# A change to a kernel

A Trainium2 kernel in Tile for eight cores. Each change is traced through the code before it is run; then its result is given, and at the end why.

## The inputs

From the reference program:

~~~python
kernel_name = 'mk_flamingo_gated_d1_seqx_r2_3557a7'
~~~

The reference program's inputs, by name, type and shape, before any split over the cores:

~~~text
x: bfloat16 [16, 512, 512]
ctx_1024: bfloat16 [16, 512, 512]
g_xattn: bfloat16 [1]
g_ffn: bfloat16 [1]
L0_xattn_Wq: bfloat16 [512, 1024]
L0_xattn_Wk: bfloat16 [512, 1024]
L0_xattn_Wv: bfloat16 [512, 1024]
L0_xattn_Wo: bfloat16 [1024, 512]
L0_ffn_W_r: bfloat16 [512, 512]
L0_ffn_W_k: bfloat16 [512, 512]
L0_ffn_W_v: bfloat16 [512, 512]
L0_ffn_mu_r: bfloat16 [512]
L0_ffn_mu_k: bfloat16 [512]
~~~

## The kernel

This version passes the check below.

~~~python
from concourse import mybir
import concourse.bass as bass
from concourse.libnrt import PhysicalAddress, get_dma_mask_from_physical, logical_to_physical_core_id
F32 = mybir.dt.float32
BF = mybir.dt.bfloat16
I32 = mybir.dt.int32
AF = mybir.ActivationFunctionType
ALU = mybir.AluOpType
B = 2
S = 512
D = 512
H = 16
NP = 8
VW = 66
EPS = 1e-5
CLAMP = 60.0
def input_shard_spec():
    ax = ("core_a", "core_b", "hbm")
    return {"x": (ax, None, None), "ctx_1024": (ax, None, None)}
def kernel(tc, ins, outs):
    nc = tc.nc
    out = outs[0]
    x_d, c_d = ins["x"], ins["ctx_1024"]
    groups = [list(range(8))]
    with (
        tc.sbuf_pool(name="const", bufs=1) as cst,
        tc.sbuf_pool(name="work", bufs=2) as wk,
        tc.sbuf_pool(name="recv", bufs=1) as rp,
        tc.psum_pool(name="ps_s", bufs=2) as ps_s,
        tc.psum_pool(name="ps_m", bufs=2) as ps_m,
        tc.psum_pool(name="ps_o", bufs=1) as ps_o,
        tc.psum_pool(name="ps_t", bufs=1) as ps_t,
    ):
        x_sb = [cst.tile([128, 4, D], BF, name=f"x{b}") for b in range(B)]
        c_sb = [wk.tile([128, 4, D], BF, name="raw", bufs=3) for b in range(B)]
        wq = cst.tile([128, 4, 1024], BF, name="wq")
        wk_ = cst.tile([128, 4, 1024], BF, name="wk_")
        wv = cst.tile([128, 4, 1024], BF, name="wv")
        wo = cst.tile([128, 8, D], BF, name="wo")
        wfrT = cst.tile([128, 4, D], BF, name="wfrT")
        wfkT = cst.tile([128, 4, D], BF, name="wfkT")
        wfvT = cst.tile([128, 4, D], BF, name="wfvT")
        def load_act(dst, src, b, lo=0, hi=4):
            nc.sync.dma_start(out=dst[:, lo:hi, :],
                              in_=src[b].rearrange("(t p) d -> p t d", p=128)[:, lo:hi, :])
        def load_w(dst, name, lo=None, hi=None):
            src = ins[name].rearrange("(c p) n -> p c n", p=128)
            if lo is None:
                nc.sync.dma_start(out=dst[:], in_=src)
            else:
                nc.sync.dma_start(out=dst[:, :, lo:hi], in_=src[:, :, lo:hi])
        load_act(c_sb[0], c_d, 0, 0, 2)
        load_act(c_sb[0], c_d, 0, 2, 4)
        load_act(x_sb[0], x_d, 0)
        load_w(wk_, "L0_xattn_Wk", 0, 512)
        load_w(wq, "L0_xattn_Wq", 0, 512)
        load_w(wv, "L0_xattn_Wv", 0, 512)
        load_w(wk_, "L0_xattn_Wk", 512, 1024)
        load_w(wq, "L0_xattn_Wq", 512, 1024)
        load_w(wv, "L0_xattn_Wv", 512, 1024)
        mu = cst.tile([128, 2, 4], BF, name="mu")
        g_raw = cst.tile([128, 2], BF, name="g_raw")
        wfk = wk.tile([128, 4, D], BF, name="raw", bufs=3)
        load_w(wfk, "L0_ffn_W_k")
        load_act(c_sb[1], c_d, 1)
        load_act(x_sb[1], x_d, 1)
        load_w(wo, "L0_xattn_Wo")
        nc.sync.dma_start(out=mu[:, 0, :], in_=ins["L0_ffn_mu_r"].rearrange("(c p) -> p c", p=128))
        nc.sync.dma_start(out=mu[:, 1, :], in_=ins["L0_ffn_mu_k"].rearrange("(c p) -> p c", p=128))
        nc.sync.dma_start(out=g_raw[:, 0:1], in_=ins["g_xattn"][:].partition_broadcast(128))
        nc.sync.dma_start(out=g_raw[:, 1:2], in_=ins["g_ffn"][:].partition_broadcast(128))
        wfr = wk.tile([128, 4, D], BF, name="raw", bufs=3)
        load_w(wfr, "L0_ffn_W_r")
        wfv = wk.tile([128, 4, D], BF, name="raw", bufs=3)
        load_w(wfv, "L0_ffn_W_v")
        ident = cst.tile([128, 128], BF, name="ident")
        nc.gpsimd.memset(ident[:], 1.0)
        nc.gpsimd.affine_select(ident[:], ident[:], [[-1, 128]], ALU.is_equal, 0.0,
                                base=0, channel_multiplier=1)
        vaug = [cst.tile([128, 4, H, VW], BF, name=f"vaug{b}") for b in range(B)]
        nc.gpsimd.memset(vaug[0][:, :, :, 64:66], 1.0)
        band = cst.tile([128, 2, 384], BF, name="band")
        nc.gpsimd.memset(band[:], 8.0 * CLAMP)
        for lo, sgn in ((0, -1), (256, 1)):
            blk = band[:, :, lo:lo + 128]
            nc.gpsimd.affine_select(blk, blk, [[0, 2], [sgn, 128]], ALU.is_ge, -16384.0,
                                    base=0, channel_multiplier=-sgn)
        nc.gpsimd.memset(vaug[1][:, :, :, 64:66], 1.0)
        every = [rp.tile([128, 7, D], BF, name=f"every{i}") for i in range(4)]
        for e in every:
            nc.gpsimd.memset(e[:].rearrange("p r d -> p (r d)").bitcast(F32), 0.0)
        muf = cst.tile([128, 2, 4], F32, name="muf")
        mub = cst.tile([128, 4, 128], BF, name="mub")
        gt = cst.tile([128, 2], F32, name="gt")
        rcs = cst.tile([128, 32, 4], F32, name="rcs")
        def small_consts():
            nc.vector.tensor_copy(muf[:], mu[:])
            nc.gpsimd.tensor_copy(mub[:], mu[:, 1, :].unsqueeze(2).to_broadcast([128, 4, 128]))
            nc.scalar.activation(gt[:], g_raw[:], AF.Tanh)
            nc.vector.tensor_scalar(gt[:, 1:2], gt[:, 1:2], 0.5, None, ALU.mult)
        def rstd_of(var, n):
            v = wk.tile([128, n], F32, name=f"nv{n}")
            nc.vector.tensor_scalar(v[:], var, EPS, None, ALU.add)
            y = wk.tile([128, n], F32, name=f"ny{n}", bufs=4)
            yi = y[:].bitcast(I32)
            nc.vector.tensor_scalar(yi, v[:].bitcast(I32), 1, None, ALU.logical_shift_right)
            nc.vector.tensor_scalar(yi, yi, -1.0, float(0x5F3759DF), ALU.mult, ALU.add)
            q = wk.tile([128, n], F32, name=f"nq{n}")
            for _ in range(2):
                if n == 1:
                    nc.vector.scalar_tensor_tensor(q[:], y[:], y[:], v[:], ALU.mult, ALU.mult)
                else:
                    nc.vector.tensor_tensor(q[:], y[:], y[:], ALU.mult)
                    nc.vector.tensor_tensor(q[:], q[:], v[:], ALU.mult)
                nc.vector.tensor_scalar(q[:], q[:], -0.5, 1.5, ALU.mult, ALU.add)
                nc.vector.tensor_tensor(y[:], y[:], q[:], ALU.mult)
            return y
        def transpose_block(dst, src, on_act=False):
            pt = ps_t.tile([128, 1024], BF, name="pt")
            for c in range(4):
                nc.tensor.transpose(pt[:, c * 128:(c + 1) * 128], src[:, c * 128:(c + 1) * 128], ident[:])
            res = pt[:, 0:512].rearrange("p (c t) -> p c t", c=4)
            if on_act:
                nc.scalar.activation(dst, res, AF.Copy)
            else:
                nc.vector.tensor_copy(dst, res)
        def stats(mv, src):
            st = wk.tile([128, 6], F32, name="st")
            nc.vector.bn_stats(st[:], src)
            nc.vector.bn_aggr(mv, st[:])
        cT = [None] * B
        xnT = [None] * B
        def prep_c(b, ts, on_act):
            if cT[b] is None:
                cT[b] = wk.tile([128, 4, S], BF, name="cT")
            for t in ts:
                transpose_block(cT[b][:, :, t * 128:(t + 1) * 128], c_sb[b][:, t, :], on_act)
        mv4 = {}
        def prep_x_stats(b):
            mv = wk.tile([128, 4, 2], F32, name="mv4")
            for t in range(4):
                stats(mv[:, t, :], x_sb[b][:, t, :])
            mv4[b] = (mv, rstd_of(mv[:, :, 1], 4))
        def prep_x(b, ts):
            if xnT[b] is None:
                xnT[b] = wk.tile([128, 4, S], BF, name="xnT")
            mv, rs = mv4[b]
            for t in ts:
                xn = wk.tile([128, D], BF, name="xn", bufs=2)
                nc.vector.tensor_scalar(xn[:], x_sb[b][:, t, :], mv[:, t, 0:1], rs[:, t:t + 1],
                                        ALU.subtract, ALU.mult)
                transpose_block(xnT[b][:, :, t * 128:(t + 1) * 128], xn[:], on_act=t % 2 == 1)
        def transpose_weight(raw, dst):
            for t in range(4):
                transpose_block(dst[:, :, t * 128:(t + 1) * 128], raw[:, t, :], on_act=t % 2 == 1)
        def proj_v(b, t, n):
            pm = ps_m.tile([128, 512], F32, name="pm")
            for c in range(4):
                nc.tensor.matmul(pm[:], lhsT=cT[b][:, c, t * 128:(t + 1) * 128],
                                 rhs=wv[:, c, n * 512:(n + 1) * 512], start=c == 0, stop=c == 3)
            nc.scalar.activation(vaug[b][:, t, n * 8:(n + 1) * 8, 0:64],
                                 pm[:].rearrange("p (h d) -> p h d", h=8), AF.Copy)
        kT, qT = {}, {}
        def proj(dst, nm, w, src, b, p):
            pm = ps_m.tile([128, 512], F32, name="pm")
            for c in range(4):
                nc.tensor.matmul(pm[:], lhsT=w[:, c, p * 128:(p + 1) * 128], rhs=src[b][:, c, :],
                                 start=c == 0, stop=c == 3)
            t = wk.tile([128, S], BF, name=nm, bufs=12)
            nc.scalar.activation(t[:], pm[:], AF.Copy)
            dst[b, p] = t
        def proj_k(b, p):
            proj(kT, "kT", wk_, cT, b, p)
        def proj_q(b, p):
            proj(qT, "qT", wq, xnT, b, p)
        def kblocks(i):
            return [j for j in (i - 1, i, i + 1) if 0 <= j < 4]
        def scores(b, i, p):
            js = kblocks(i)
            w = 128 * len(js)
            k, q = kT[b, p], qT[b, p]
            sp = ps_s.tile([128, 2, 512], F32, name="sp")
            for n, j in enumerate(js):
                for h in range(2):
                    nc.tensor.matmul(sp[:, h, n * 128:(n + 1) * 128],
                                     lhsT=k[64 * h:64 * h + 64, j * 128:(j + 1) * 128],
                                     rhs=q[64 * h:64 * h + 64, i * 128:(i + 1) * 128], start=True, stop=True)
            sc = wk.tile([128, 2, 384], F32, name="sc", bufs=3)
            off = 128 if i == 0 else 0
            PT = wk.tile([128, 2, 384], BF, name="PT", bufs=4)
            nc.vector.scalar_tensor_tensor(sc[:, :, 0:w], sp[:, :, 0:w], -8.0 * CLAMP,
                                           band[:, :, off:off + w], ALU.max, ALU.min)
            nc.scalar.activation(PT[:, :, 0:w], sc[:, :, 0:w], AF.Exp, scale=0.125)
            return PT
        ons, pos, ots = {}, {}, {}
        def attend(b, i, p, PT):
            js = kblocks(i)
            r = b * 4 + i
            if p == 0:
                ons[r] = wk.tile([128, 1024], BF, name="on", bufs=2)
            if p % 2 == 0:
                pos[r] = ps_o.tile([128, 4, 65], F32, name="po")
            po = pos[r]
            for h in range(2):
                for n, j in enumerate(js):
                    nc.tensor.matmul(po[:, 2 * (p % 2) + h, :], lhsT=PT[:, h, n * 128:(n + 1) * 128],
                                     rhs=vaug[b][:, j, 2 * p + h, 0:65],
                                     start=n == 0, stop=n == len(js) - 1)
            if p % 2:
                rc = rcs[:, r * 4 + p // 2, :].unsqueeze(2)
                nc.vector.reciprocal(rc, po[:, :, 64:65])
                g = p // 2
                nc.vector.tensor_tensor(ons[r][:, g * 256:(g + 1) * 256].rearrange("p (h d) -> p h d", h=4),
                                        po[:, :, 0:64], rc.to_broadcast([128, 4, 64]), ALU.mult)
            if p in (3, 7):
                if p == 3:
                    ots[r] = wk.tile([128, 8, 128], BF, name="ot", bufs=2)
                transpose_block(ots[r][:, p - 3:p + 1, :], ons[r][:, (p - 3) * 128:(p + 1) * 128])
        x1s = {}
        x2T = {}
        mixed = {}
        def out_proj(b, t):
            r = b * 4 + t
            pm = ps_m.tile([128, 512], F32, name="pm")
            for p in range(NP):
                nc.tensor.matmul(pm[:], lhsT=ots[r][:, p, :], rhs=wo[:, p, :],
                                 start=p == 0, stop=p == NP - 1)
            x1 = wk.tile([128, D], F32, name="x1", bufs=3)
            nc.vector.scalar_tensor_tensor(x1[:], pm[:], gt[:, 0:1], x_sb[b][:, t, :], ALU.mult, ALU.add)
            x1s[r] = x1
            mv = wk.tile([128, 2], F32, name="mv1", bufs=4)
            stats(mv[:], x1[:])
            rs = rstd_of(mv[:, 1:2], 1)
            nb = wk.tile([128, 1], F32, name="nb", bufs=4)
            nc.vector.scalar_tensor_tensor(nb[:], mv[:, 0:1], -1.0, rs[:], ALU.mult, ALU.mult)
            xn = wk.tile([128, D], BF, name="xn", bufs=2)
            nc.scalar.activation(xn[:], x1[:], AF.Identity, bias=nb[:], scale=rs[:])
            return xn
        def turn(b, t, xn):
            r = b * 4 + t
            x2 = wk.tile([128, 4, 130], BF, name="x2T", bufs=3)
            if t == 0:
                nc.gpsimd.memset(x2[:, :, 0:2], 0.0)
            else:
                nc.gpsimd.tensor_copy(x2[:, :, 0:2], x2T[r - 1][:, :, 128:130])
            transpose_block(x2[:, :, 2:130], xn[:], on_act=True)
            x2T[r] = x2
        def mix(b, t):
            r = b * 4 + t
            cur = x2T[r][:, :, 2:130]
            prv = x2T[r][:, :, 1:129]
            df = wk.tile([128, 4, 128], BF, name="df", bufs=2)
            nc.vector.tensor_tensor(df[:], cur, prv, ALU.subtract)
            xr = wk.tile([128, 4, 128], BF, name="xr", bufs=2)
            xk = wk.tile([128, 4, 128], BF, name="xk", bufs=2)
            nc.vector.tensor_tensor(xk[:], df[:], mub[:], ALU.mult)
            nc.vector.tensor_tensor(xk[:], xk[:], prv, ALU.add)
            for c in range(4):
                nc.gpsimd.tensor_scalar(xr[:, c, :], df[:, c, :], muf[:, 0, c:c + 1], None, ALU.mult)
            nc.gpsimd.tensor_tensor(xr[:], xr[:], prv, ALU.add)
            mixed[r] = (xr, xk)
        def ffn_k(b, t):
            xr, xk = mixed[b * 4 + t]
            pk = ps_m.tile([128, 512], F32, name="pm")
            for n in range(4):
                for c in range(4):
                    nc.tensor.matmul(pk[:, n * 128:(n + 1) * 128], lhsT=wfkT[:, c, n * 128:(n + 1) * 128],
                                     rhs=xk[:, c, :], start=c == 0, stop=c == 3)
            ka = wk.tile([128, 512], F32, name="ka", bufs=1)
            nc.scalar.activation(ka[:], pk[:], AF.Relu)
            ks = wk.tile([128, 512], BF, name="ks")
            nc.scalar.activation(ks[:], ka[:], AF.Square)
            return ks
        def ffn_r(b, t):
            xr, xk = mixed[b * 4 + t]
            pr = ps_m.tile([128, 512], F32, name="pm")
            for c in range(4):
                nc.tensor.matmul(pr[:], lhsT=xr[:, c, :], rhs=wfrT[:, c, :], start=c == 0, stop=c == 3)
            sg = wk.tile([128, D], F32, name="sg")
            nc.scalar.activation(sg[:], pr[:], AF.Tanh, scale=0.5)
            return sg
        def ffn_v(b, t, ks, sg):
            pv = ps_m.tile([128, 512], F32, name="pm")
            for c in range(4):
                nc.tensor.matmul(pv[:], lhsT=ks[:, c * 128:(c + 1) * 128], rhs=wfvT[:, c, :], start=c == 0, stop=c == 3)
            nc.vector.scalar_tensor_tensor(sg[:], sg[:], 1.0, pv[:], ALU.add, ALU.mult)
            y = wk.tile([128, D], BF, name="y")
            nc.vector.scalar_tensor_tensor(y[:], sg[:], gt[:, 1:2], x1s[b * 4 + t][:], ALU.mult, ALU.add)
            return y
        outv = out.rearrange("(r b) s d -> b s r d", r=8)
        def gather(cc, b, t, y):
            rows = slice(t * 128, (t + 1) * 128)
            nc.sync.dma_start(out=outv[b, rows, 0, :], in_=y[:])
            for arm in tc.SwitchCoreId([mybir.EngineType.Pool], n=256):
                first = arm.logical - arm.logical % 8
                phys = [logical_to_physical_core_id(first + r, arm.node_id_4, trn_type="TRN2") for r in range(8)]
                masks = [get_dma_mask_from_physical(p, phys[0]) for p in phys]
                r = arm.logical % 8
                if r:
                    to = PhysicalAddress.from_phys(phys[0])
                    cc.remote_dma(every[t][:, r - 1, :], y[:], remote_sem=cc.sems[t], pid=to.pnc,
                                  routing_id=to.rid, dma_engine_mask=masks[r])
                else:
                    if t == 0:
                        cc.wait_entry_barrier(synchronizes=[e[:] for e in every])
                    inc = sum(bin(m).count("1") for m in masks[1:])
                    cc.wait_inc(cc.sems[t], inc, acquire=[every[t][:]])
            nc.sync.dma_start(out=outv[b, rows, 1:8, :], in_=every[t][:])
        def post(b):
            with tc.collective(replica_groups=groups, shared_outs=[e[:] for e in every], sems=4,
                               stream=f"post{b}") as cc:
                for t in range(4):
                    while b * 4 + t not in done:
                        yield False
                    xn = out_proj(b, t)
                    yield True
                    yield True
                    turn(b, t, xn)
                    yield True
                    mix(b, t)
                    yield True
                    ks = ffn_k(b, t)
                    yield True
                    sg = ffn_r(b, t)
                    yield True
                    y = ffn_v(b, t, ks, sg)
                    gather(cc, b, t, y)
                    yield True
        done = set()
        def posts():
            yield from post(0)
            yield from post(1)
        units = [(r // 4, r % 4, p) for r in range(8) for p in range(NP)]
        before = {n: [] for n in range(64)}
        for p in range(NP):
            before[p] += [lambda p=p: proj_k(0, p), lambda p=p: proj_q(0, p)]
        before[2] += [lambda: proj_v(0, 0, 0), lambda: proj_v(0, 1, 0)]
        before[5] += [lambda: proj_v(0, 0, 1), lambda: proj_v(0, 1, 1)]
        before[8] += [small_consts, lambda: transpose_weight(wfk, wfkT)]
        before[9] += [lambda: proj_v(0, 2, 0), lambda: prep_c(1, (0, 1), False)]
        before[10] += [lambda: prep_c(1, (2, 3), False), lambda: prep_x_stats(1)]
        before[11] += [lambda: prep_x(1, (0, 1)), lambda: transpose_weight(wfr, wfrT)]
        before[12] += [lambda: prep_x(1, (2, 3)), lambda: proj_v(0, 2, 1)]
        before[13] += [lambda: transpose_weight(wfv, wfvT)]
        before[15] += [lambda: proj_v(0, 3, 0)]
        before[17] += [lambda: proj_v(0, 3, 1)]
        for p in range(4):
            before[19 + 3 * p] += [lambda p=p: proj_k(1, p)]
            before[20 + 3 * p] += [lambda p=p: proj_q(1, p)]
        for p in range(4, 8):
            before[32 + (p - 4)] += [lambda p=p: proj_k(1, p), lambda p=p: proj_q(1, p)]
        before[30] += [lambda: proj_v(1, 0, 0)]
        before[31] += [lambda: proj_v(1, 1, 0)]
        before[35] += [lambda: proj_v(1, 0, 1)]
        before[36] += [lambda: proj_v(1, 1, 1)]
        before[40] += [lambda: proj_v(1, 2, 0)]
        before[42] += [lambda: proj_v(1, 2, 1)]
        before[46] += [lambda: proj_v(1, 3, 0)]
        before[48] += [lambda: proj_v(1, 3, 1)]
        LA = 2
        prep_c(0, range(4), True)
        prep_x_stats(0)
        prep_x(0, range(4))
        back = posts()
        PTs = {}
        for n in range(64 + LA):
            if n < 64:
                for f in before[n]:
                    f()
                PTs[n] = scores(*units[n])
            m = n - LA
            if m >= 0:
                b, i, p = units[m]
                attend(b, i, p, PTs.pop(m))
                if p == 7:
                    done.add(b * 4 + i)
                next(back, None)
        for _ in back:
            pass
~~~

## The check

Each version is built for the chip and then run in the instruction-level simulator with its race detector on. The run must end, and the outputs must be finite and agree with the reference within bounds. A version can fail by a data race, a semaphore race, a deadlock, NaN or inf, wrong values, a read of memory that it has not written, or a refusal by the build. The simulator fills memory that was never written with NaN and refuses most reads of bytes that still belong to an earlier tile. Tile gives a tile its slot at its first write; tiles of one tag take their slots in the order in which the code first writes them, while other ready work may be reordered; a deadlock over slots is found when the kernel is built.

## Change 1, to the kernel above

~~~diff
--- before.py
+++ after.py
@@ -98,25 +98,21 @@
             nc.gpsimd.tensor_copy(mub[:], mu[:, 1, :].unsqueeze(2).to_broadcast([128, 4, 128]))
             nc.scalar.activation(gt[:], g_raw[:], AF.Tanh)
             nc.vector.tensor_scalar(gt[:, 1:2], gt[:, 1:2], 0.5, None, ALU.mult)
-        def rstd_of(var, n):
+        def rstd_of(eng, var, n):
             v = wk.tile([128, n], F32, name=f"nv{n}")
-            nc.vector.tensor_scalar(v[:], var, EPS, None, ALU.add)
+            eng.tensor_scalar(v[:], var, EPS, None, ALU.add)
             y = wk.tile([128, n], F32, name=f"ny{n}", bufs=4)
             yi = y[:].bitcast(I32)
-            nc.vector.tensor_scalar(yi, v[:].bitcast(I32), 1, None, ALU.logical_shift_right)
-            nc.vector.tensor_scalar(yi, yi, -1.0, float(0x5F3759DF), ALU.mult, ALU.add)
+            eng.tensor_scalar(yi, v[:].bitcast(I32), -0.5, float(0x5F3759DF), ALU.mult, ALU.add)
             q = wk.tile([128, n], F32, name=f"nq{n}")
             for _ in range(2):
-                if n == 1:
-                    nc.vector.scalar_tensor_tensor(q[:], y[:], y[:], v[:], ALU.mult, ALU.mult)
-                else:
-                    nc.vector.tensor_tensor(q[:], y[:], y[:], ALU.mult)
-                    nc.vector.tensor_tensor(q[:], q[:], v[:], ALU.mult)
-                nc.vector.tensor_scalar(q[:], q[:], -0.5, 1.5, ALU.mult, ALU.add)
-                nc.vector.tensor_tensor(y[:], y[:], q[:], ALU.mult)
+                eng.tensor_tensor(q[:], y[:], y[:], ALU.mult)
+                eng.tensor_tensor(q[:], q[:], v[:], ALU.mult)
+                eng.tensor_scalar(q[:], q[:], -0.5, 1.5, ALU.mult, ALU.add)
+                eng.tensor_tensor(y[:], y[:], q[:], ALU.mult)
             return y
         def transpose_block(dst, src, on_act=False):
-            pt = ps_t.tile([128, 1024], BF, name="pt")
+            pt = ps_t.tile([128, 512], BF, name="pt")
             for c in range(4):
                 nc.tensor.transpose(pt[:, c * 128:(c + 1) * 128], src[:, c * 128:(c + 1) * 128], ident[:])
             res = pt[:, 0:512].rearrange("p (c t) -> p c t", c=4)
@@ -136,11 +132,11 @@
             for t in ts:
                 transpose_block(cT[b][:, :, t * 128:(t + 1) * 128], c_sb[b][:, t, :], on_act)
         mv4 = {}
-        def prep_x_stats(b):
+        def prep_x_stats(b, eng):
             mv = wk.tile([128, 4, 2], F32, name="mv4")
             for t in range(4):
                 stats(mv[:, t, :], x_sb[b][:, t, :])
-            mv4[b] = (mv, rstd_of(mv[:, :, 1], 4))
+            mv4[b] = (mv, rstd_of(eng, mv[:, :, 1], 4))
         def prep_x(b, ts):
             if xnT[b] is None:
                 xnT[b] = wk.tile([128, 4, S], BF, name="xnT")
@@ -187,9 +183,12 @@
                                      rhs=q[64 * h:64 * h + 64, i * 128:(i + 1) * 128], start=True, stop=True)
             sc = wk.tile([128, 2, 384], F32, name="sc", bufs=3)
             off = 128 if i == 0 else 0
-            PT = wk.tile([128, 2, 384], BF, name="PT", bufs=4)
             nc.vector.scalar_tensor_tensor(sc[:, :, 0:w], sp[:, :, 0:w], -8.0 * CLAMP,
                                            band[:, :, off:off + w], ALU.max, ALU.min)
+            return sc
+        def expo(b, i, p, sc):
+            w = 128 * len(kblocks(i))
+            PT = wk.tile([128, 2, 384], BF, name="PT", bufs=4)
             nc.scalar.activation(PT[:, :, 0:w], sc[:, :, 0:w], AF.Exp, scale=0.125)
             return PT
         ons, pos, ots = {}, {}, {}
@@ -212,38 +211,49 @@
                 g = p // 2
                 nc.vector.tensor_tensor(ons[r][:, g * 256:(g + 1) * 256].rearrange("p (h d) -> p h d", h=4),
                                         po[:, :, 0:64], rc.to_broadcast([128, 4, 64]), ALU.mult)
-            if p in (3, 7):
-                if p == 3:
-                    ots[r] = wk.tile([128, 8, 128], BF, name="ot", bufs=2)
-                transpose_block(ots[r][:, p - 3:p + 1, :], ons[r][:, (p - 3) * 128:(p + 1) * 128])
+        def flip_on(r, half):
+            if half == 0:
+                ots[r] = wk.tile([128, 8, 128], BF, name="ot", bufs=2)
+            transpose_block(ots[r][:, 4 * half:4 * half + 4, :], ons[r][:, 512 * half:512 * half + 512])
         x1s = {}
         x2T = {}
-        mixed = {}
+        mixed, kss, sgs = {}, {}, {}
         def out_proj(b, t):
             r = b * 4 + t
             pm = ps_m.tile([128, 512], F32, name="pm")
             for p in range(NP):
                 nc.tensor.matmul(pm[:], lhsT=ots[r][:, p, :], rhs=wo[:, p, :],
                                  start=p == 0, stop=p == NP - 1)
+            pms[r] = pm
+        pms, xns = {}, {}
+        def norm2(b, t):
+            r = b * 4 + t
             x1 = wk.tile([128, D], F32, name="x1", bufs=3)
-            nc.vector.scalar_tensor_tensor(x1[:], pm[:], gt[:, 0:1], x_sb[b][:, t, :], ALU.mult, ALU.add)
+            nc.vector.scalar_tensor_tensor(x1[:], pms.pop(r)[:], gt[:, 0:1], x_sb[b][:, t, :], ALU.mult, ALU.add)
             x1s[r] = x1
+            st = wk.tile([128, 6], F32, name="st")
+            nc.vector.bn_stats(st[:], x1[:])
             mv = wk.tile([128, 2], F32, name="mv1", bufs=4)
-            stats(mv[:], x1[:])
-            rs = rstd_of(mv[:, 1:2], 1)
+            nc.vector.bn_aggr(mv[:], st[:])
+            rs = rstd_of(nc.gpsimd, mv[:, 1:2], 1)
             nb = wk.tile([128, 1], F32, name="nb", bufs=4)
-            nc.vector.scalar_tensor_tensor(nb[:], mv[:, 0:1], -1.0, rs[:], ALU.mult, ALU.mult)
+            nc.gpsimd.tensor_tensor(nb[:], mv[:, 0:1], rs[:], ALU.mult)
+            nc.gpsimd.tensor_scalar(nb[:], nb[:], -1.0, None, ALU.mult)
+            xns[r] = (rs, nb)
+        def apply2(b, t):
+            r = b * 4 + t
+            rs, nb = xns[r]
             xn = wk.tile([128, D], BF, name="xn", bufs=2)
-            nc.scalar.activation(xn[:], x1[:], AF.Identity, bias=nb[:], scale=rs[:])
-            return xn
-        def turn(b, t, xn):
+            nc.scalar.activation(xn[:], x1s[r][:], AF.Identity, bias=nb[:], scale=rs[:])
+            xns[r] = xn
+        def turn(b, t):
             r = b * 4 + t
             x2 = wk.tile([128, 4, 130], BF, name="x2T", bufs=3)
             if t == 0:
                 nc.gpsimd.memset(x2[:, :, 0:2], 0.0)
             else:
                 nc.gpsimd.tensor_copy(x2[:, :, 0:2], x2T[r - 1][:, :, 128:130])
-            transpose_block(x2[:, :, 2:130], xn[:], on_act=True)
+            transpose_block(x2[:, :, 2:130], xns.pop(r)[:], on_act=True)
             x2T[r] = x2
         def mix(b, t):
             r = b * 4 + t
@@ -270,7 +280,7 @@
             nc.scalar.activation(ka[:], pk[:], AF.Relu)
             ks = wk.tile([128, 512], BF, name="ks")
             nc.scalar.activation(ks[:], ka[:], AF.Square)
-            return ks
+            kss[b * 4 + t] = ks
         def ffn_r(b, t):
             xr, xk = mixed[b * 4 + t]
             pr = ps_m.tile([128, 512], F32, name="pm")
@@ -278,11 +288,15 @@
                 nc.tensor.matmul(pr[:], lhsT=xr[:, c, :], rhs=wfrT[:, c, :], start=c == 0, stop=c == 3)
             sg = wk.tile([128, D], F32, name="sg")
             nc.scalar.activation(sg[:], pr[:], AF.Tanh, scale=0.5)
-            return sg
-        def ffn_v(b, t, ks, sg):
+            sgs[b * 4 + t] = sg
+        def ffn_v(b, t):
+            ks = kss.pop(b * 4 + t)
             pv = ps_m.tile([128, 512], F32, name="pm")
             for c in range(4):
                 nc.tensor.matmul(pv[:], lhsT=ks[:, c * 128:(c + 1) * 128], rhs=wfvT[:, c, :], start=c == 0, stop=c == 3)
+            pms[b * 4 + t] = pv
+        def finish(b, t):
+            sg, pv = sgs.pop(b * 4 + t), pms.pop(b * 4 + t)
             nc.vector.scalar_tensor_tensor(sg[:], sg[:], 1.0, pv[:], ALU.add, ALU.mult)
             y = wk.tile([128, D], BF, name="y")
             nc.vector.scalar_tensor_tensor(y[:], sg[:], gt[:, 1:2], x1s[b * 4 + t][:], ALU.mult, ALU.add)
@@ -306,74 +320,70 @@
                     inc = sum(bin(m).count("1") for m in masks[1:])
                     cc.wait_inc(cc.sems[t], inc, acquire=[every[t][:]])
             nc.sync.dma_start(out=outv[b, rows, 1:8, :], in_=every[t][:])
-        def post(b):
-            with tc.collective(replica_groups=groups, shared_outs=[e[:] for e in every], sems=4,
-                               stream=f"post{b}") as cc:
-                for t in range(4):
-                    while b * 4 + t not in done:
-                        yield False
-                    xn = out_proj(b, t)
-                    yield True
-                    yield True
-                    turn(b, t, xn)
-                    yield True
-                    mix(b, t)
-                    yield True
-                    ks = ffn_k(b, t)
-                    yield True
-                    sg = ffn_r(b, t)
-                    yield True
-                    y = ffn_v(b, t, ks, sg)
-                    gather(cc, b, t, y)
-                    yield True
-        done = set()
-        def posts():
-            yield from post(0)
-            yield from post(1)
+        def gathers():
+            for b in range(B):
+                with tc.collective(replica_groups=groups, shared_outs=[e[:] for e in every], sems=4,
+                                   stream=f"post{b}") as cc:
+                    for t in range(4):
+                        yield
+                        gather(cc, b, t, finish(b, t))
+            yield
+        gath = gathers()
+        next(gath)
+        NU = 64
         units = [(r // 4, r % 4, p) for r in range(8) for p in range(NP)]
-        before = {n: [] for n in range(64)}
+        A, Z = {}, {}
+        def put(where, n, *fs):
+            where.setdefault(n, []).extend(fs)
+        L = lambda f, *a: (lambda: f(*a))
+        for p in range(1, NP):
+            put(Z, p - 1, L(proj_k, 0, p), L(proj_q, 0, p))
+        put(Z, 0, L(proj_v, 0, 0, 0))
+        put(Z, 1, L(proj_v, 0, 1, 0))
+        put(Z, 3, L(proj_v, 0, 0, 1))
+        put(Z, 4, L(proj_v, 0, 1, 1))
+        put(Z, 5, small_consts, L(prep_x_stats, 1, nc.gpsimd))
+        for k, f in enumerate((L(proj_v, 0, 2, 0), L(prep_c, 1, (0, 1), True), L(prep_x, 1, (0,)),
+                               L(proj_v, 0, 2, 1), L(prep_c, 1, (2, 3), True), L(prep_x, 1, (1,)),
+                               L(transpose_weight, wfk, wfkT), L(proj_v, 0, 3, 0),
+                               L(prep_x, 1, (2,)), L(transpose_weight, wfr, wfrT), L(proj_v, 0, 3, 1),
+                               L(prep_x, 1, (3,)), L(transpose_weight, wfv, wfvT))):
+            put(Z, 7 + k, f)
         for p in range(NP):
-            before[p] += [lambda p=p: proj_k(0, p), lambda p=p: proj_q(0, p)]
-        before[2] += [lambda: proj_v(0, 0, 0), lambda: proj_v(0, 1, 0)]
-        before[5] += [lambda: proj_v(0, 0, 1), lambda: proj_v(0, 1, 1)]
-        before[8] += [small_consts, lambda: transpose_weight(wfk, wfkT)]
-        before[9] += [lambda: proj_v(0, 2, 0), lambda: prep_c(1, (0, 1), False)]
-        before[10] += [lambda: prep_c(1, (2, 3), False), lambda: prep_x_stats(1)]
-        before[11] += [lambda: prep_x(1, (0, 1)), lambda: transpose_weight(wfr, wfrT)]
-        before[12] += [lambda: prep_x(1, (2, 3)), lambda: proj_v(0, 2, 1)]
-        before[13] += [lambda: transpose_weight(wfv, wfvT)]
-        before[15] += [lambda: proj_v(0, 3, 0)]
-        before[17] += [lambda: proj_v(0, 3, 1)]
-        for p in range(4):
-            before[19 + 3 * p] += [lambda p=p: proj_k(1, p)]
-            before[20 + 3 * p] += [lambda p=p: proj_q(1, p)]
-        for p in range(4, 8):
-            before[32 + (p - 4)] += [lambda p=p: proj_k(1, p), lambda p=p: proj_q(1, p)]
-        before[30] += [lambda: proj_v(1, 0, 0)]
-        before[31] += [lambda: proj_v(1, 1, 0)]
-        before[35] += [lambda: proj_v(1, 0, 1)]
-        before[36] += [lambda: proj_v(1, 1, 1)]
-        before[40] += [lambda: proj_v(1, 2, 0)]
-        before[42] += [lambda: proj_v(1, 2, 1)]
-        before[46] += [lambda: proj_v(1, 3, 0)]
-        before[48] += [lambda: proj_v(1, 3, 1)]
-        LA = 2
-        prep_c(0, range(4), True)
-        prep_x_stats(0)
-        prep_x(0, range(4))
-        back = posts()
-        PTs = {}
-        for n in range(64 + LA):
-            if n < 64:
-                for f in before[n]:
+            put(Z, 21 + 2 * p, L(proj_k, 1, p))
+            put(Z, 22 + 2 * p, L(proj_q, 1, p))
+        put(Z, 31, L(proj_v, 1, 0, 0))
+        put(Z, 32, L(proj_v, 1, 1, 0))
+        put(Z, 36, L(proj_v, 1, 0, 1))
+        put(Z, 37, L(proj_v, 1, 1, 1))
+        put(Z, 39, L(proj_v, 1, 2, 0))
+        put(Z, 41, L(proj_v, 1, 2, 1))
+        put(Z, 46, L(proj_v, 1, 3, 0))
+        put(Z, 48, L(proj_v, 1, 3, 1))
+        for r in range(8):
+            b, t = r // 4, r % 4
+            n = 8 * r
+            for off, f in ((6, L(flip_on, r, 0)), (10, L(flip_on, r, 1)), (11, L(out_proj, b, t)),
+                           (12, L(norm2, b, t)), (13, L(apply2, b, t)), (14, L(turn, b, t)),
+                           (15, L(mix, b, t)), (16, L(ffn_k, b, t)), (17, L(ffn_r, b, t)),
+                           (18, L(ffn_v, b, t)), (19, lambda: next(gath))):
+                put(A, n + off, f)
+        E = mybir.EngineType
+        with tc.manual_schedule(engines={E.PE, E.Activation, E.DVE, E.Pool}):
+            prep_c(0, range(4), True)
+            prep_x_stats(0, nc.vector)
+            proj_k(0, 0)
+            prep_x(0, range(4))
+            proj_q(0, 0)
+            scs, PTs = {}, {}
+            for n in range(max(A) + 1):
+                if 1 <= n <= NU:
+                    PTs[n - 1] = expo(*units[n - 1], scs.pop(n - 1))
+                if n < NU:
+                    scs[n] = scores(*units[n])
+                for f in A.get(n, ()):
                     f()
-                PTs[n] = scores(*units[n])
-            m = n - LA
-            if m >= 0:
-                b, i, p = units[m]
-                attend(b, i, p, PTs.pop(m))
-                if p == 7:
-                    done.add(b * 4 + i)
-                next(back, None)
-        for _ in back:
-            pass
+                if 2 <= n < NU + 2:
+                    attend(*units[n - 2], PTs.pop(n - 2))
+                for f in Z.get(n, ()):
+                    f()
~~~

### Trace

1. The diff, hunk by hunk.
   - `rstd_of(eng, var, n)`: engine passed in; shift folded into `-0.5` on the int32 view; the n==1 fused op is dropped. Tags nv, ny, nq.
   - `pt` shrinks to [128, 512] BF in `ps_t`.
   - `prep_x_stats(b, eng)`.
   - `scores` returns `sc`; new `expo` writes `PT`.
   - `flip_on` takes the `ot` transposes out of `attend`.
   - `out_proj` splits into `out_proj`, `norm2`, `apply2`; `pm` is held in `pms`. `turn` reads `xns`.
   - `ffn_k`, `ffn_r`, `ffn_v` store into `kss`, `sgs`, `pms`; `finish` makes `y`.
   - `gathers` replaces `post`/`posts`; same `every`, same four semaphores per collective.
   - Tables `A` and `Z` replace `before`; a `manual_schedule` covers PE, Activation, DVE, Pool.

2. `rstd_of`. Is `eng.tensor_scalar(yi, v[:].bitcast(I32), -0.5, float(0x5F3759DF), ALU.mult, ALU.add)` right and legal on Pool? The arithmetic is fp32 on the integer value, so the result is magic minus half the bits, with rounding error far below what the Newton steps remove. All operands are SBUF, so Pool may touch them. `nb` becomes mean times rs, then times -1.0: the same value as before. This one closes on values.

3. PSUM. `sp` is 4 KiB per partition, two banks, times 2 = 4; `pm` 2; `po` 1; `pt` 1 KiB padded to one bank, 1. The total is 8 of 8 banks, so it fits.

4. Do held `pm` tiles starve the two slots? `out_proj` r writes at A(8r+11) and `norm2` reads at A(8r+12); `ffn_v` writes at A(8r+18) and `finish` reads at A(8r+19). Only Z(8r+11) and Z(8r+18) lie between. Z(11) is `prep_c`, Z(18) is `prep_x`, Z(26) is one `proj_q`, Z(27) one `proj_k`, Z(34) one `proj_q`, Z(35) one `proj_k`. One extra tile fits in the second slot and is freed by ACT. At n = 19, `finish` 0 is put before `out_proj` 1, because r runs outermost. No slot cycle arises.

5. `kT`/`qT`, 12 slots. The thirteenth `kT` is (1,4) at Z(29); it reuses (0,0), last read by unit 24 at step 24. `qT` (1,4) at Z(30) likewise. (1,7) is written at Z(35)/Z(36) and read at step 39.

6. `sc` and `PT`. Step n runs `expo` for n-1, `scores` n, the A list, `attend` n-2, then Z. `PTs[n-2]` was made at step n-1. At n = 64 `expo` handles unit 63, and at 65 `attend` handles it. The indices hold at both ends.

7. `vaug`. Unit 0 is attended at step 2; `proj_v(0,0,0)` and `(0,1,0)` are in Z(0), Z(1). Unit 4 at step 6 needs Z(3), Z(4). Unit 8 at 10 needs block 2: Z(7). Unit 12 at 14: Z(10). Unit 16 at 18: Z(14). Unit 20 at 22: Z(17). For b = 1: 34 after 31 and 32; 38 after 36 and 37; 42 after 39; 46 after 41; 50 after 46; 54 after 48. Every value block precedes its read.

8. `flip_on`. Half 0 at A(8r+6) reads columns from p = 3, attended at step 8r+5. Half 1 at A(8r+10) reads p = 7, attended at step 8r+9. `ons[r+2]` first appears at step 8r+18, after the last read of `ons[r]`.

9. Chain tags. `xn` from A(8r+13) is read at A(8r+14), with no `prep_x` between. `x1` lives from 8r+12 to 8r+19 with three slots. `x2T[r-1]` is still held when `turn` r reads it, with three slots. `gt`, `muf`, `mub` come at Z(5), before A(12) and A(15).

10. `gathers`. The first `next` enters the post0 collective; the r = 3 call runs `gather(0, 3)`, leaves it and enters post1; r = 7 finishes. Entry signals and waits keep their former order. How the builder treats a collective opened outside the `manual_schedule` and closed inside is not in the printed lines, so nothing rests on it.

11. Transposed FFN weights: who writes them before the first read? The list is enumerated by `put(Z, 7 + k, f)`:
   - k=0 `proj_v(0,2,0)`, 1 `prep_c`, 2 `prep_x (0,)`, 3 `proj_v(0,2,1)`, 4 `prep_c`, 5 `prep_x (1,)`;
   - k=6 `transpose_weight, wfk, wfkT`: Z(13); first read `ffn_k` at A(16). Closed.
   - k=7 `proj_v`, 8 `prep_x (2,)`, 9 `transpose_weight, wfr, wfrT`: Z(16); first read `ffn_r` at A(17). Closed by one step.
   - k=10 `proj_v`, 11 `prep_x (3,)`, 12 `transpose_weight, wfv, wfvT`: Z(19).

12. First read of `wfvT`: `(18, L(ffn_v, b, t))` with r = 0 gives A(18), so `ffn_v(0, 0)` issues four matmuls with `rhs=wfvT[:, c, :]` at step 18. The only writer is `transpose_weight(wfv, wfvT)` in Z(19), one step later and, inside its step, after the A list. Can a reorder save it? Dependencies follow the order in which the code issues accesses: the later transposes become writers after a reader, so they wait for the matmul, not the reverse. Nothing else writes `wfvT`: the `load_w(wfv, ...)` fills the raw tile. In the old kernel `before[13]` wrote it ahead of any `ffn_v`.

13. What does that read meet? `wfvT` is a `cst` tile whose slot comes at first write, so at step 18 it has neither a written byte nor an earlier owner of its own data. The defect is a read of memory never written; NaN in `pv` would only follow from it.

14. Weighing. Slots, banks, values and the other orders close on their counts. The `wfvT` read precedes its sole write in the code on every schedule, by one step, for r = 0. The forecast is a failure by a read of never-written memory; NaN downstream or a refusal at build of the unplaced tile would be the same fault under another label.

Verdict before the run: it reads memory that it has not written, or goes out of bounds (chance of passing: 3 in 100).

### Result

The version read memory that it had not written, or went out of bounds.

~~~text
concourse.bass_interp.WorkerFailure: Worker process crashed during simulation: 1 (exit code 1), 2 (exit code 1), 3 (exit code 1), 4 (exit code 1), 5 (exit code 1), 6 (exit code 1), 7 (exit code 1), 8 (exit code 1)
Worker 1 raised RuntimeError: Attempt to read data for sbuf tensor wfvT_125 (id: 16) accessed memory that's uninitialized
(The other workers' errors are in this exception's `raised`, and on stderr.)
~~~

## Trying a fix

Steps 11 and 12 hold the fault: the message names `wfvT_125` as uninitialized, the tile that `ffn_v(0, 0)` reads at A(18) and that only Z(19) writes. A repair must put that transpose no later than Z(17); trading places with `proj_v(0, 3, 1)` does so.

~~~diff
--- before.py
+++ after.py
@@ -347,6 +347,7 @@
                                L(proj_v, 0, 2, 1), L(prep_c, 1, (2, 3), True), L(prep_x, 1, (1,)),
                                L(transpose_weight, wfk, wfkT), L(proj_v, 0, 3, 0),
-                               L(prep_x, 1, (2,)), L(transpose_weight, wfr, wfrT), L(proj_v, 0, 3, 1),
-                               L(prep_x, 1, (3,)), L(transpose_weight, wfv, wfvT))):
+                               L(prep_x, 1, (2,)), L(transpose_weight, wfr, wfrT),
+                               L(transpose_weight, wfv, wfvT),
+                               L(prep_x, 1, (3,)), L(proj_v, 0, 3, 1))):
             put(Z, 7 + k, f)
         for p in range(NP):
~~~

All of `wfvT` is now written in Z(17), before A(18). `proj_v(0, 3, 1)` lands in Z(19), and unit 20 first reads its half of block 3 at step 22. At step 19 `finish` 0 frees one `pm` before `out_proj` 1 takes one, so the second slot serves `proj_v`. The raw `wfv` needs a slot freed by Z(13) at the latest. What remains is a fault after step 18 that the crash hid, most likely in the gathers. Chance of passing: 87 in 100.

The patched version passed the check.

The run bears out the order, and the check finds no second fault behind the stop; the patched version was not run on a chip. It cures the fault and keeps the whole change. It gives up slack: `proj_v(0, 3, 1)` moves from Z(17) to Z(19), still ahead of step 22. The try's "must put that transpose no later than Z(17)" is too strong: a later offset in `(18, L(ffn_v, b, t))`, with `finish` behind it, would order the pair too.

## Why change 1 failed

Dependencies follow the order in which the code issues accesses, so a write issued after a read can only wait for that read. The order here comes from the step numbers: the position in the `enumerate` tuple puts the write in Z(19), and the offset 18 puts the read in A(18). Since the A list runs before the Z list within a step, Z(18) would have been too late as well. In the original kernel `before[13]` issued these transposes, and `ffn_v` for the first block came at n = 15.

A chip would be harmed too (not run): the code multiplies `ks` by whatever bytes lie there, so the output rows of block 0 of batch 0 would be wrong.

The trace in hindsight. The forecast was right, and step 12 decided it on the recount in step 11. Those steps hold, as do step 3 on the PSUM banks, step 5 on the `kT` and `qT` reuse and step 7 on the `proj_v` places. The result settles the doubt left in step 14: the build accepted the kernel, and the simulator stopped on the read itself, not on a later NaN. Step 10 set aside a collective opened outside `manual_schedule` and closed inside; the patched version keeps that form and passes, so the check finds no fault in it.

To carry over. When work is moved into step tables, compute for each buffer the step of its write and of its first read, together with the order of the lists inside a step; a list filled by `enumerate` needs every entry counted out.
